# A change to a kernel

A Trainium2 kernel in Tile. Each change is traced through the code before it is run; then its result is given, and at the end why.

## The inputs

The reference program's inputs, by name, type and shape:

~~~text
x: float32 [8, 100, 512]
ctx_1024: float32 [8, 722, 512]
L0_attn_Wi: float32 [512, 512]
L0_attn_bi: float32 [512]
L0_attn_Wg: float32 [512, 512]
L0_attn_bg: float32 [512]
L0_attn_Wo: float32 [512, 512]
L0_attn_bo: float32 [512]
L0_xattn_gamma_media: float32 [512]
L0_xattn_beta_media: float32 [512]
L0_xattn_gamma_lat: float32 [512]
L0_xattn_beta_lat: float32 [512]
L0_xattn_Wq: float32 [512, 1024]
L0_xattn_bq: float32 [1024]
L0_xattn_Wkv: float32 [512, 2048]
L0_xattn_bkv: float32 [2048]
L0_xattn_Wo: float32 [1024, 512]
L0_xattn_bo: float32 [512]
L0_ffn_Wr: float32 [512, 8]
L0_ffn_br: float32 [8]
L0_ffn_W1: float32 [8, 512, 2048]
L0_ffn_W2: float32 [8, 2048, 512]
~~~

## The kernel

This version passes the check below.

~~~python
from contextlib import ExitStack
import concourse.bass as bass
import concourse.tile as tile
from concourse import mybir
from concourse.masks import make_identity
from concourse._compat import with_exitstack
F32 = mybir.dt.float32
FR = mybir.dt.float32r
F16 = mybir.dt.float16
I32 = mybir.dt.int32
U32 = mybir.dt.uint32
AF = mybir.ActivationFunctionType
ALU = mybir.AluOpType
AX = mybir.AxisListType
PSUM = bass.MemoryType.PSUM
DRAM = bass.MemoryType.DRAM
P = 128
B, TQ, D = 8, 100, 512
NT = B * TQ
KD = D // P
M = 722
S = M + TQ
NKT = 7
H, DH = 8, 128
INNER = H * DH
NE, FF = 8, 2048
EPS = 1e-5
SCALE = DH ** -0.5
ROWS = H * TQ
MANUAL = {mybir.EngineType.PE, mybir.EngineType.DVE, mybir.EngineType.Activation}
class Kern:
    def __init__(self, ctx, tc, io):
        self.tc, self.nc, self.io = tc, tc.nc, io
        nc = tc.nc
        self.const = ctx.enter_context(tc.tile_pool(name="const", bufs=1))
        self.dram = ctx.enter_context(tc.tile_pool(name="scratch", bufs=1, space=DRAM))
        self.ps = ctx.enter_context(tc.tile_pool(name="ps", bufs=2, space=PSUM))
        self.small = ctx.enter_context(tc.tile_pool(name="small", bufs=4))
        self.ident = self.const.tile([P, P], F32, name="ident")
        make_identity(nc, self.ident)
        self.nw = 0
        self.mhalf = self.const.tile([P, 8], F32, name="mhalf")
        nc.gpsimd.memset(self.mhalf, -0.5)
    def pools(self, st):
        return lambda n, bufs, side="left": st.enter_context(
            self.tc.tile_pool(name=n, bufs=bufs, side=side, reuse_waits="tile"))
    def big(self, name):
        return self.ps.tile([P, 2, 512], F32, tag="big", name=name)
    def acc(self, name):
        return self.ps.tile([P, 512], F32, tag="acc", name=name)
    def tr(self, name):
        return self.ps.tile([P, 4, P], F32, tag="tr", name=name)
    def split(self, hi, lo, src):
        self.nc.scalar.copy(hi, src)
        self.nc.vector.tensor_tensor(lo, src, hi.bitcast(F32), ALU.subtract)
    def mm3(self, out, pairs):
        n = len(pairs)
        for i, ((ah, al), (bh, bl)) in enumerate(pairs):
            self.nc.tensor.matmul(out, al, bh, start=(i == 0), stop=False)
            self.nc.tensor.matmul(out, ah, bl, start=False, stop=False)
            self.nc.tensor.matmul(out, ah, bh, start=False, stop=(i == n - 1))
    def rows_bcast(self, pool, src, n, parts, name):
        t = pool.tile([parts, n], F32, name=name)
        self.nc.sync.dma_start(t, src.rearrange("(o n) -> o n", o=1).to_broadcast([parts, n]))
        return t
    def rstd(self, out, var, n, parts):
        self.nc.vector.tensor_scalar(out, var, EPS, None, ALU.add)
        self.nc.gpsimd.tensor_tensor(out, out, self.mhalf[:parts, :n], ALU.pow)
    def stats(self, mv, src, parts):
        st = self.small.tile([P, 6], F32, tag="st", name="st")
        self.nc.vector.bn_stats(st[:parts], src)
        self.nc.vector.bn_aggr(mv, st[:parts])
    def norm(self, out, src, parts, act=False):
        mv = self.small.tile([P, 2], F32, tag="mv", name="mv")[:parts]
        r = self.small.tile([P, 1], F32, tag="r", name="r")[:parts]
        self.stats(mv, src, parts)
        self.rstd(r, mv[:, 1:2], 1, parts)
        if act:
            self.nc.vector.scalar_tensor_tensor(mv[:, 0:1], mv[:, 0:1], -1.0, r, ALU.mult, ALU.mult)
            self.nc.scalar.activation(out, src, AF.Identity, bias=mv[:, 0:1], scale=r)
        else:
            self.nc.vector.tensor_scalar(out, src, mv[:, 0:1], r, ALU.subtract, ALU.mult)
    def norm_affine(self, out, src, g, b, parts):
        mv = self.small.tile([P, 2], F32, tag="mv", name="mv")[:parts]
        r = self.small.tile([P, 1], F32, tag="r", name="r")[:parts]
        self.stats(mv, src, parts)
        self.rstd(r, mv[:, 1:2], 1, parts)
        self.nc.vector.scalar_tensor_tensor(out, src, mv[:, 0:1], g, ALU.subtract, ALU.mult)
        self.nc.vector.scalar_tensor_tensor(out, out, r, b, ALU.mult, ALU.add)
    def transpose_split(self, hi, lo, src, parts, name):
        t = self.tr(name)
        for k in range(KD):
            self.nc.tensor.transpose(t[:, k, :parts], src[:, k * P:(k + 1) * P], self.ident[:parts, :parts])
        self.split(hi, lo, t[:, :, :parts])
    def weight(self, raws, splits, src, name):
        i = self.nw
        self.nw += 1
        raw = raws[i % len(raws)].tile([P, 4, 512], F32, tag="wraw", name=name + "_raw")
        self.nc.sync.dma_start(raw, src)
        sp = splits[i % len(splits)]
        hi = sp.tile([P, 4, 512], FR, tag="whi", name=name + "_hi")
        lo = sp.tile([P, 4, 512], FR, tag="wlo", name=name + "_lo")
        self.split(hi, lo, raw)
        return hi, lo
    def phase_ab(self, cst):
        nc, tc, io = self.nc, self.tc, self.io
        self.x1d = self.dram.tile([B, TQ, D], F32, name="x1d")
        self.lnd = self.dram.tile([2, B, TQ, D], F32, name="lnd")
        self.lntd = self.dram.tile([2, B, P, KD, TQ], F32, name="lntd")
        self.qpd = [self.dram.tile([P, KD, 4, ROWS], F32, name=f"qpd{i}") for i in range(2)]
        with ExitStack() as st:
            pool = self.pools(st)
            one, t2, wp = pool("ab1", 1), pool("abt", 3), pool("abw", 3)
            a2s, ast = st.enter_context(ExitStack()), st.enter_context(ExitStack())
            a2 = self.pools(a2s)("a2", 2, "right")
            wa = self.pools(ast)("wa", 1, "right")
            def col(src, n, name):
                t = one.tile([P, n], F32, name=name)
                nc.scalar.dma_start(t, src.rearrange("(t p) -> p t", p=P), allow_slow_non_contiguous=True)
                return t
            def piece(w, et, name):
                raw = wp.tile([P, KD, 256], F32, tag="wraw", name=name + "_raw")
                nc.sync.dma_start(raw, io[w][:, et * 256:(et + 1) * 256].rearrange("(k p) e -> p k e", p=P))
                t = [wa.tile([P, KD, 256], FR, name=f"{name}_{i}") for i in range(2)]
                nc.scalar.copy(t[0], raw)
                (nc.gpsimd if name == "wg0" else nc.vector).tensor_tensor(t[1], raw, t[0].bitcast(F32), ALU.subtract)
                return t
            def weight(src, name):
                hi = wp.tile([P, 4, 512], FR, tag="whi", name=name + "_hi")
                lo = wp.tile([P, 4, 512], FR, tag="wlo", name=name + "_lo")
                for i in range(2):
                    raw = wp.tile([P, 2, 512], F32, tag="wraw", name=f"{name}_raw{i}")
                    k = slice(2 * i, 2 * i + 2)
                    nc.sync.dma_start(raw, src[:, k, :])
                    self.split(hi[:, k, :], lo[:, k, :], raw)
                return hi, lo
            xnT = [one.tile([P, KD, NT], FR, tag=f"T{i}", name=f"xnT{i}") for i in range(2)]
            def load_x(p):
                x = a2.tile([TQ, 2, D], F32, tag="x", name=f"x{p}")
                nc.sync.dma_start(x, io["x"][2 * p:2 * p + 2].rearrange("b t d -> t b d"))
                return x
            def norm_x(p, x):
                for j in range(2):
                    b = 2 * p + j
                    xn = a2.tile([TQ, D], F32, tag="xn", name=f"xn{b}")
                    self.norm(xn, x[:, j, :], TQ, act=p > 1)
                    c = slice(b * TQ, (b + 1) * TQ)
                    self.transpose_split(xnT[0][:, :, c], xnT[1][:, :, c], xn, TQ, f"xnp{b}")
            xs = [load_x(0), load_x(1)]
            bg, bi = col(io["bg"], 4, "bg"), col(io["bi"], 4, "bi")
            norm_x(0, xs[0])
            wg = [piece("WgT", 0, "wg0")]
            wi = [piece("WiT", 0, "wi0")]
            norm_x(1, xs[1])
            wg.append(piece("WgT", 1, "wg1"))
            wi.append(piece("WiT", 1, "wi1"))
            xs = [load_x(2), load_x(3)]
            wo = weight(io["WoT"].rearrange("(k p) e -> p k e", p=P), "wo")
            bq = col(io["bq"], H, "bq")
            bo = self.rows_bcast(one, io["bo"], D, TQ, "bo")
            gl = self.rows_bcast(one, io["gl"], D, TQ, "gl")
            bl = self.rows_bcast(one, io["bl"], D, TQ, "bl")
            self.gm = self.rows_bcast(self.const, io["gm"], D, P, "gm")
            self.bm = self.rows_bcast(self.const, io["bm"], D, P, "bm")
            hT = [[t2.tile([P, 2, NT], FR, tag=f"h{i}", name=f"hT{i}_{p}") for i in range(2)] for p in range(2)]
            def gates(hf, et):
                c = slice(hf * 400, hf * 400 + 400)
                e = slice(et % 2 * P, (et % 2 + 1) * P)
                pt = self.big(f"ug{hf}{et}")
                for i, w in ((1, wg[et // 2]), (0, wi[et // 2])):
                    self.mm3(pt[:, i, :400], [((w[0][:, k, e], w[1][:, k, e]), (xnT[0][:, k, c], xnT[1][:, k, c])) for k in range(KD)])
                g = a2.tile([P, 2, 400], F32, tag="g", name=f"g{hf}{et}")
                g, u = g[:, 0, :], g[:, 1, :]
                nc.scalar.activation(g, pt[:, 1, :400], AF.Sigmoid, bias=bg[:, et:et + 1])
                nc.vector.tensor_scalar(u, g, -1.0, 1.0, ALU.mult, ALU.add)
                nc.vector.scalar_tensor_tensor(u, pt[:, 0, :400], bi[:, et:et + 1], u, ALU.add, ALU.mult)
                nc.vector.memset(g.rearrange("p (b t) -> p b t", t=TQ)[:, :, 0:1], 0.0)
                h = a2.tile([P, 400], F32, tag="h", name=f"h{hf}{et}")
                nc.vector.tensor_tensor_scan(h, g, u, 0.0, ALU.mult, ALU.add)
                t = hT[et // 2]
                self.split(t[0][:, et % 2, c], t[1][:, et % 2, c], h)
            lnT = []
            def latents(b):
                if not lnT:
                    lnT.extend(one.tile([P, KD, NT], FR, tag=f"T{i}", name=f"lnT{i}") for i in range(2))
                c = slice(b * TQ, (b + 1) * TQ)
                x = a2.tile([TQ, D], F32, tag="xr", name=f"xr{b}")
                nc.sync.dma_start(x, io["x"][b])
                nc.gpsimd.tensor_tensor(x, x, bo, ALU.add)
                o = self.acc(f"o{b}")
                self.mm3(o[:TQ], [((hT[k // 2][0][:, k % 2, c], hT[k // 2][1][:, k % 2, c]), (wo[0][:, k, :], wo[1][:, k, :])) for k in range(KD)])
                nc.vector.tensor_tensor(x, x, o[:TQ], ALU.add)
                nc.sync.dma_start(self.x1d[b], x)
                y = a2.tile([TQ, D], F32, tag="y", name=f"lat{b}")
                self.norm(y, x, TQ, act=True)
                self.norm_affine(y, y, gl, bl, TQ)
                return y
            def latents2(b, y):
                c = slice(b * TQ, (b + 1) * TQ)
                self.transpose_split(lnT[0][:, :, c], lnT[1][:, :, c], y, TQ, f"lnp{b}")
                t0 = a2.tile([TQ, D], FR, tag="ln0", bufs=1, name=f"ln0_{b}")
                t1 = a2.tile([TQ, D], FR, tag="ln1", bufs=1, name=f"ln1_{b}")
                nc.scalar.copy(t0, y)
                nc.gpsimd.tensor_tensor(t1, y, t0.bitcast(F32), ALU.subtract)
                for i, t in ((0, t0), (1, t1)):
                    nc.sync.dma_start(self.lnd[i, b], t.bitcast(F32))
                    nc.sync.dma_start(self.lntd[i, b], lnT[i][:, :, c].bitcast(F32))
            wqk = {}
            qTs = {}
            def qk_weights(hh):
                cw = slice(hh * 512, hh * 512 + 512)
                wqk[hh] = (weight(io["Wq"][:, cw].rearrange("(k p) e -> p k e", p=P), f"wq{hh}"),
                           weight(io["WkT"][cw, :].rearrange("(h p) d -> p h d", p=P), f"wk{hh}"))
            def q_heads(hp, hf):
                if hf == 0:
                    qTs[hp] = [t2.tile([P, 2, NT], FR, tag=f"h{i}", name=f"qT{i}_{hp}") for i in range(2)]
                c = slice(hf * 400, hf * 400 + 400)
                w = wqk[hp // 2][0]
                pt = self.big(f"q{hp}_{hf}")
                for j in range(2):
                    e = slice((2 * hp + j) % 4 * P, ((2 * hp + j) % 4 + 1) * P)
                    self.mm3(pt[:, j, :400], [((w[0][:, k, e], w[1][:, k, e]), (lnT[0][:, k, c], lnT[1][:, k, c])) for k in range(KD)])
                for j in range(2):
                    h = 2 * hp + j
                    nc.scalar.activation(qTs[hp][0][:, j, c], pt[:, j, :400], AF.Identity, bias=bq[:, h:h + 1])
                    nc.vector.scalar_tensor_tensor(qTs[hp][1][:, j, c], pt[:, j, :400], bq[:, h:h + 1], qTs[hp][0][:, j, c].bitcast(F32), ALU.add, ALU.subtract)
            def q_keys(hp, hf):
                c = slice(hf * 400, hf * 400 + 400)
                w, q = wqk[hp // 2][1], qTs[hp]
                for dt in range(KD):
                    d = slice(dt * P, (dt + 1) * P)
                    if dt % 2:
                        pt = [self.acc(f"qp{hp}{dt}{hf}{j}") for j in range(2)]
                    else:
                        pt = self.big(f"qp{hp}{dt}{hf}")
                        pt = [pt[:, j, :] for j in range(2)]
                    stg = sp.tile([P, 4, 2, TQ], F32, tag="s", name=f"stg{hp}{dt}{hf}")
                    for j in range(2):
                        h = (2 * hp + j) % 4
                        self.mm3(pt[j][:, :400], [((w[0][:, h, d], w[1][:, h, d]), (q[0][:, j, c], q[1][:, j, c]))])
                    for j in range(2):
                        eng = nc.scalar.copy if j else nc.vector.tensor_copy
                        eng(stg[:, :, j, :], pt[j][:, :400].rearrange("p (b q) -> p b q", q=TQ))
                    nc.sync.dma_start(self.qpd[hf][:, dt, :, hp * 200:(hp + 1) * 200], stg.rearrange("p b j q -> p b (j q)"))
            gates(0, 0)
            gates(0, 1)
            norm_x(2, xs[0])
            gates(0, 2)
            norm_x(3, xs[1])
            gates(0, 3)
            ys = {}
            for b in range(4):
                gates(1, b)
                if b > 1:
                    latents2(b - 2, ys[b - 2])
                ys[b] = latents(b)
            ast.close()
            sp = pool("stg", 5)
            qk_weights(0)
            ys[4] = latents(4)
            latents2(2, ys[2])
            ys[5] = latents(5)
            latents2(3, ys[3])
            q_heads(0, 0)
            ys[6] = latents(6)
            latents2(4, ys[4])
            ys[7] = latents(7)
            q_heads(1, 0)
            latents2(5, ys[5])
            q_keys(0, 0)
            latents2(6, ys[6])
            q_keys(1, 0)
            latents2(7, ys[7])
            a2s.close()
            self.media(cst)
            self.load(0)
            q_heads(0, 1)
            q_heads(1, 1)
            q_keys(0, 1)
            qk_weights(1)
            q_heads(2, 0)
            self.prep(0, 0)
            q_keys(1, 1)
            self.prep(0, 1)
            q_heads(2, 1)
            self.prep(0, 2)
            q_keys(2, 0)
            self.prep(0, 3)
            q_heads(3, 0)
            self.prep(0, 4)
            q_keys(2, 1)
            self.prep(0, 5)
            q_heads(3, 1)
            q_keys(3, 0)
            q_keys(3, 1)
    def media(self, cst):
        pool = self.pools(cst)
        self.rawp, self.xta = pool("craw", 8, "right"), pool("cxta", 1, "right")
        self.raws, self.xts = {}, {}
    def load_rows(self, b):
        for kt in range(6):
            n = min(P, M - kt * P)
            self.raws[b, kt] = self.rawp.tile([P, D], F32, tag="raw", name=f"raw{b}_{kt}")
            self.nc.sync.dma_start(self.raws[b, kt][:n], self.io["ctx"][b, kt * P:kt * P + n, :])
    def load_latents(self, b):
        self.xts[b] = [(self.xtb if b % 2 else self.xta).tile([P, KD, S], FR, tag=f"xt{i}", name=f"xt{i}_{b}") for i in range(2)]
        for i in range(2):
            self.nc.sync.dma_start(self.xts[b][i][:, :, M:].bitcast(F32), self.lntd[i, b])
    def load(self, b):
        self.load_latents(b)
        self.load_rows(b)
    def media_norm(self, b, kt):
        n = min(P, M - kt * P)
        x = self.raws[b, kt][:n]
        self.norm_affine(x, x, self.gm[:n], self.bm[:n], n)
    def media_turn(self, b, kt):
        n = min(P, M - kt * P)
        c = slice(kt * P, kt * P + n)
        self.transpose_split(self.xts[b][0][:, :, c], self.xts[b][1][:, :, c], self.raws[b, kt][:n], n, f"xp{b}_{kt}")
    def prep(self, b, kt):
        self.media_norm(b, kt)
        self.media_turn(b, kt)
    def phase_c(self, cst):
        nc, tc, io = self.nc, self.tc, self.io
        self.otd = [self.dram.tile([P, KD, 4, ROWS], F32, name=f"otd{i}") for i in range(2)]
        with ExitStack() as st:
            pool = self.pools(st)
            ap = pool("ca", 2, "right")
            self.xtb, qp, two, xnp, one = pool("cxtb", 1), pool("cq", 3), pool("c2", 2), pool("cxn", 9), pool("c1", 1)
            self.init_slots(one)
            groups = [(0, (128, 128)), (256, (128, 128)), (512, (128, 128, 32))]
            raws, xts, xns = self.raws, self.xts, {}
            def keys(b, kt):
                if kt == 6:
                    n = S - 6 * P
                    t = xnp.tile([P, D], FR, tag="x6", bufs=2, name=f"x6_{b}")
                    nc.gpsimd.memset(t[32:64].bitcast(F32), 0.0)
                    for i in range(2):
                        nc.sync.dma_start(t[64 * i:64 * i + n].bitcast(F32), self.lnd[i, b, 6 * P - M:])
                    xns[b, kt] = t
                    return
                t = [xnp.tile([P, D], FR, tag=f"xn{i}", name=f"xn{i}_{b}_{kt}") for i in range(2)]
                xns[b, kt] = t
                n = min(P, M - kt * P)
                nc.scalar.copy(t[0][:n], raws[b, kt][:n])
                if kt == 5:
                    for i in range(2):
                        nc.sync.dma_start(t[i][n:].bitcast(F32), self.lnd[i, b, :P - n])
            def keys_low(b, kt):
                if kt < 6:
                    n = min(P, M - kt * P)
                    t = xns[b, kt]
                    nc.vector.tensor_tensor(t[1][:n], raws.pop((b, kt))[:n], t[0][:n].bitcast(F32), ALU.subtract)
            def queries(u):
                b, (r0, rows) = u // 3, groups[u % 3]
                n = sum(rows)
                raw = qp.tile([P, KD, 288], F32, tag="qraw", bufs=2, name=f"qraw{u}")
                nc.sync.dma_start(raw[:, :, :n], self.qpd[b // 4][:, :, b % 4, r0:r0 + n])
                t = qp.tile([P, KD, 576], FR, tag="q", name=f"q_{u}")
                nc.scalar.copy(t[:, :, :n], raw[:, :, :n])
                nc.vector.tensor_tensor(t[:, :, 320:], raw[:, :, :256], t[:, :, :256].bitcast(F32), ALU.subtract)
                if n > 256:
                    nc.vector.tensor_tensor(t[:, :, 288:320], raw[:, :, 256:], t[:, :, 256:288].bitcast(F32), ALU.subtract)
                return t
            class Rows:
                def __init__(me, u, j, at):
                    me.u, me.j, me.at, me.n = u, j, at, groups[u % 3][1][j]
                    me.c = slice(j * P, j * P + me.n)
                def products(me):
                    u, j, n, q, xt = me.u, me.j, me.n, qs[me.u], xts[me.u // 3]
                    sp = self.big(f"s{u}_{j}")
                    for i, (k0, k1) in enumerate(((0, 512), (512, S))):
                        o = sp[:n, i, :k1 - k0]
                        if n == P:
                            self.mm3(o, [((q[:, k, j * P:j * P + P], q[:, k, 320 + j * P:320 + j * P + P]), (xt[0][:, k, k0:k1], xt[1][:, k, k0:k1])) for k in range(KD)])
                        else:
                            both = sp[:2 * n, i, :k1 - k0]
                            nc.tensor.matmul(both, q[:, 0, 256:320], xt[0][:, 0, k0:k1], start=True, stop=False)
                            for k in range(KD):
                                nc.tensor.matmul(o, q[:, k, 256:288], xt[1][:, k, k0:k1], start=False, stop=False)
                            for k in range(1, KD):
                                nc.tensor.matmul(both, q[:, k, 256:320], xt[0][:, k, k0:k1], start=False, stop=(k == KD - 1))
                    me.s = sp.rearrange("p a c -> p (a c)")[:, :S]
                    me.a = ap.tile([P, 886], F32, tag="a", name=f"a{u}_{j}")
                    nc.gpsimd.memset(me.a[:n, S:832], 0.0)
                def fold(me):
                    n = me.n
                    nc.scalar.copy(me.a[:n, :S], me.s[n:2 * n])
                    nc.vector.tensor_tensor(me.a[:n, :S], me.s[:n], me.a[:n, :S], ALU.add)
                    me.s = me.a[:, :S]
                def max(me):
                    n = me.n
                    me.mx = self.small.tile([P, 1], F32, tag="mx", name="mx")[:n]
                    me.sm = self.small.tile([P, 1], F32, tag="sm", name="sm")[:n]
                    nc.vector.tensor_reduce(me.mx, me.s[:n], AX.X, ALU.max)
                    nc.vector.tensor_scalar(me.mx, me.mx, -SCALE, None, ALU.mult)
                def exp(me):
                    nc.scalar.activation(me.a[:me.n, :S], me.s[:me.n], AF.Exp, bias=me.mx, scale=SCALE, accum_out=me.sm)
                def divide(me):
                    n, a = me.n, me.a
                    nc.vector.reciprocal(me.sm, me.sm)
                    nc.scalar.mul(a[:n, :S], a[:n, :S], me.sm)
                    nc.gpsimd.tensor_copy(a[:n, 832:], a[:n, 6 * P:S])
                def softmax(me):
                    me.max()
                    me.exp()
                    me.divide()
                def turn(me, k0, k1):
                    n = me.n
                    me.t = self.tr(f"at{me.u}_{me.j}_{k0}")
                    if n < P:
                        me.t = me.t.rearrange("p k n -> p (k n)")[:, :NKT * n].rearrange("p (k n) -> p k n", n=n)
                    for k in range(k0, k1):
                        kp = min(P, 886 - k * P)
                        nc.tensor.transpose(me.t[:kp, k - k0, :n], me.a[:n, k * P:k * P + kp], self.ident[:n, :n])
                def put(me, k0, k1, off=0):
                    kp = min(P, 886 - k0 * P)
                    at = me.at
                    self.split(at[0][:kp, k0:k1, me.c], at[1][:kp, k0:k1, me.c], me.t[:kp, off:off + k1 - k0, :me.n])
                def turn_put(me, k0, k1):
                    me.turn(k0, k1)
                    me.put(k0, k1)
            class Values:
                def __init__(me, u, at):
                    me.u, me.at, me.b, me.n = u, at, u // 3, sum(groups[u % 3][1])
                    me.ot = two.tile([P, KD, 288], F32, tag="ot", name=f"ot{u}")
                    me.o = {}
                def products(me, dt):
                    at, n = me.at, me.n
                    d = slice(dt * P, (dt + 1) * P)
                    o = me.o[dt] = self.acc(f"o{me.u}_{dt}")[:, :n]
                    for kt in range(6):
                        x = xns[me.b, kt]
                        nc.tensor.matmul(o, x[1][:, d], at[0][:, kt, :n], start=(kt == 0), stop=False)
                        nc.tensor.matmul(o, x[0][:, d], at[1][:, kt, :n], start=False, stop=False)
                        nc.tensor.matmul(o, x[0][:, d], at[0][:, kt, :n], start=False, stop=False)
                    x = xns[me.b, 6]
                    nc.tensor.matmul(o, x[:118, d], at[0][:118, 6, :n], start=False, stop=False)
                    nc.tensor.matmul(o, x[:54, d], at[1][:54, 6, :n], start=False, stop=True)
                def copy(me, dt):
                    (nc.scalar.copy if dt % 2 else nc.vector.tensor_copy)(me.ot[:, dt, :me.n], me.o[dt])
                    if dt == KD - 1:
                        r0 = groups[me.u % 3][0]
                        nc.sync.dma_start(self.otd[me.b // 4][:, :, me.b % 4, r0:r0 + me.n], me.ot[:, :, :me.n])
            class Nothing:
                def products(me, dt):
                    pass
                copy = products
            class Norms:
                def __init__(me, u):
                    b = u // 3 + 1
                    me.tiles = [(raws[b, kt], min(P, M - kt * P)) for kt in range(u % 3 * 2, u % 3 * 2 + 2)] if b < B else []
                def stats(me):
                    if not me.tiles:
                        return
                    me.mv = self.small.tile([P, 2, 2], F32, tag="mv2", name="mv2")
                    me.r = self.small.tile([P, 2], F32, tag="r2", name="r2")
                    st = self.small.tile([P, 2, 6], F32, tag="st2", name="st2")
                    n = min(n for x, n in me.tiles)
                    for i, (x, n) in enumerate(me.tiles):
                        nc.vector.bn_stats(st[:n, i, :], x[:n])
                    for i, (x, n) in enumerate(me.tiles):
                        nc.vector.bn_aggr(me.mv[:n, i, :], st[:n, i, :])
                    if n == P:
                        self.rstd(me.r, me.mv[:, :, 1], 2, P)
                    else:
                        for i, (x, n) in enumerate(me.tiles):
                            self.rstd(me.r[:n, i:i + 1], me.mv[:n, i, 1:2], 1, n)
                def center(me):
                    for i, (x, n) in enumerate(me.tiles):
                        nc.vector.scalar_tensor_tensor(x[:n], x[:n], me.mv[:n, i, 0:1], self.gm[:n], ALU.subtract, ALU.mult)
                def scale(me):
                    for i, (x, n) in enumerate(me.tiles):
                        nc.vector.scalar_tensor_tensor(x[:n], x[:n], me.r[:n, i:i + 1], self.bm[:n], ALU.mult, ALU.add)
            def turn_media(u, i):
                b = u // 3 + 1
                if b < B:
                    self.media_turn(b, u % 3 * 2 + i)
            def unit(u, v, norm):
                b = u // 3
                if u % 3 == 0 and b + 1 < B:
                    self.load_latents(b + 1)
                if (u + 1) % 3 == 0 and b + 2 < B:
                    self.load_rows(b + 2)
                self.fill_slots(u)
                at = [two.tile([P, NKT, 288], FR, tag=f"at{i}", name=f"at{i}_{u}") for i in range(2)]
                r = [Rows(u, j, at) for j in range(len(groups[u % 3][1]))]
                kts = ((0, 1, 2), (3, 4, 5, 6), ())[u % 3]
                for kt in kts:
                    keys(b, kt)
                if u + 1 < 3 * B:
                    qs[u + 1] = queries(u + 1)
                norm.scale()
                norm = Norms(u + 1)
                r[0].products()
                r[0].softmax()
                for kt in kts:
                    keys_low(b, kt)
                r[1].products()
                if len(r) == 2:
                    r[0].turn(0, 4)
                    r[1].max()
                    r[0].put(0, 4)
                    r[1].exp()
                    r[0].turn_put(4, 6)
                    r[1].divide()
                    v.products(0)
                    r[0].turn_put(6, 7)
                    v.copy(0)
                    norm.stats()
                    v.products(1)
                    r[1].turn_put(0, 4)
                    v.copy(1)
                    r[1].turn_put(4, 6)
                    norm.center()
                    v.products(2)
                    v.copy(2)
                    r[1].turn_put(6, 7)
                    turn_media(u, 0)
                    v.products(3)
                    v.copy(3)
                else:
                    r[1].softmax()
                    r[0].turn_put(0, 4)
                    r[2].products()
                    r[0].turn_put(4, 6)
                    r[2].fold()
                    r[2].max()
                    v.products(0)
                    r[0].turn_put(6, 7)
                    r[2].exp()
                    v.copy(0)
                    r[1].turn_put(0, 4)
                    norm.stats()
                    v.products(1)
                    r[2].divide()
                    v.copy(1)
                    r[1].turn_put(4, 6)
                    norm.center()
                    v.products(2)
                    r[1].turn_put(6, 7)
                    v.copy(2)
                    turn_media(u, 0)
                    v.products(3)
                    v.copy(3)
                    r[2].turn(0, 7)
                    r[2].put(0, 6)
                    r[2].put(6, 7, 6)
                turn_media(u, 1)
                return at, norm
            qs = {0: queries(0)}
            v = Nothing()
            self.load_rows(1)
            norm = Norms(0)
            norm.stats()
            norm.center()
            with tc.manual_schedule(engines=MANUAL):
                for u in range(3 * B):
                    at, norm = unit(u, v, norm)
                    v = Values(u, at)
                for dt in range(KD):
                    v.products(dt)
                    v.copy(dt)
    def init_slots(self, one):
        nc = self.nc
        W, NO = D + 4, 6
        self.xsd = self.dram.tile([NE * P, W], F32, name="xsd")
        self.xod = self.dram.tile([NO * P, W], F32, name="xod")
        empty = one.tile([P, W], F32, name="empty")
        nc.gpsimd.memset(empty, 0.0)
        nc.gpsimd.memset(empty[:, D + 2:D + 3].bitcast(U32), 4 * NT)
        self.empty = empty
    def fill_slots(self, i):
        if i < NE:
            self.nc.sync.dma_start(self.xsd[i * P:(i + 1) * P, :], self.empty)
        elif i < NE + 6:
            self.nc.sync.dma_start(self.xod[(i - NE) * P:(i - NE + 1) * P, :], self.empty)
    def phase_de(self):
        nc, tc, io = self.nc, self.tc, self.io
        NO, W = 6, D + 4
        self.x2d = self.dram.tile([NT, D], F32, name="x2d")
        with ExitStack() as st:
            pool = self.pools(st)
            raws, splits = [], []
            for i in range(4):
                if i < 2:
                    raws.append(pool(f"er{i}", 1))
                splits.append(pool(f"es{i}", 1))
            one = pool("e1", 1)
            self.nw = 0
            eo = one.tile([1, NO], I32, name="eo")
            nov = one.tile([1, 1], I32, name="nov")
            xs = one.tile([TQ, B, W], F32, name="xs")
            slot = one.tile([TQ, B], U32, name="slot")
            self.oslot = one.tile([TQ, B], U32, name="oslot")
            wp = (raws, splits)
            more = st.enter_context(ExitStack())
            self.dense(wp, xs, slot, eo, nov, more)
            self.experts(wp, xs, slot, eo, nov)
    def dense(self, wp, xs, slot, eo, nov, more):
        nc, tc, io = self.nc, self.tc, self.io
        W, NO = D + 4, 6
        with ExitStack() as st:
            pool = self.pools(st)
            orp, op = self.pools(more)("dor", 2, "right"), self.pools(more)("dop", 2, "right")
            d1, two, small = pool("d1", 1), pool("d2", 2), self.small
            def loads(hf, hp):
                raw = orp.tile([P, KD, 4, 200], F32, tag="oraw", name=f"oraw{hf}{hp}")
                nc.sync.dma_start(raw, self.otd[hf][:, :, :, hp * 200:(hp + 1) * 200])
                return raw
            def value_weight(i):
                return self.weight(*wp, io["Wv"][:, i * 512:(i + 1) * 512].rearrange("(k p) e -> p k e", p=P), f"wv{i}")
            def out_weight(i):
                return self.weight(*wp, io["Wox"][i * 512:(i + 1) * 512, :].rearrange("(h p) d -> p h d", p=P), f"wox{i}")
            raws = {(0, 0): loads(0, 0), (0, 1): loads(0, 1)}
            wv, wo = [value_weight(0), value_weight(1)], []
            bv = d1.tile([P, H], F32, name="bv")
            nc.sync.dma_start(bv, io["bv"].rearrange("(t p) -> p t", p=P), allow_slow_non_contiguous=True)
            wr = d1.tile([P, KD, NE], F32, name="wr")
            nc.sync.dma_start(wr, io["Wr"].rearrange("(k p) e -> p k e", p=P), allow_slow_non_contiguous=True)
            box = self.rows_bcast(d1, io["box"], D, TQ, "box")
            br = self.rows_bcast(d1, io["br"], NE, TQ, "br")
            iot = d1.tile([TQ, NE], F32, name="iot")
            nc.gpsimd.iota(iot, [[1, NE]], base=0, channel_multiplier=0, allow_small_or_imprecise_dtypes=True)
            tok = d1.tile([TQ, B], U32, name="tok")
            nc.gpsimd.iota(tok, [[TQ, B]], base=0, channel_multiplier=1)
            for i in (1, 2):
                nc.gpsimd.tensor_copy(xs[:, :, D + i].bitcast(U32), tok)
            nc.gpsimd.memset(xs[:, :, D + 3], 0.0)
            tri = d1.tile([TQ, TQ], F16, name="tri")
            ones = d1.tile([TQ, TQ], F16, name="ones")
            nc.gpsimd.memset(ones, 1.0)
            nc.gpsimd.affine_select(tri, ones, [[1, TQ]], ALU.is_ge, 0.0, base=0, channel_multiplier=-1)
            oh = d1.tile([TQ, B, NE], F16, name="oh")
            cum = d1.tile([TQ, B + 1, NE], F16, name="cum")
            nc.vector.memset(cum[:, 0, :], 0.0)
            t8 = lambda n, dt=F32: d1.tile([TQ, 8], dt, name=n)
            eid, rank = t8("eid"), t8("rank")
            ovs = {}
            V = nc.vector
            def values(hf, h):
                hp, j = h // 2, h % 2
                if j == 0:
                    ovs[hf, hp] = [two.tile([P, 2, 400], FR, tag=f"ov{i}", bufs=6, name=f"ov{i}_{hf}{hp}") for i in range(2)]
                    n = 4 * hf + hp + 1
                    if 1 < n < 8:
                        raws[n // 4, n % 4] = loads(n // 4, n % 4)
                    if h in (4, 6) and hf == 0:
                        wo.append(out_weight(h // 2 - 2))
                e = slice(h % 4 * P, (h % 4 + 1) * P)
                w, ov = wv[h // 4], ovs[hf, hp]
                t = [op.tile([P, KD, 4, TQ], FR, tag=f"ot{i}", name=f"ots{i}_{hf}{h}") for i in range(2)]
                self.split(t[0], t[1], raws[hf, hp][:, :, :, j * TQ:(j + 1) * TQ])
                a = self.big(f"ov{hf}{h}")[:, 0, :400]
                f = [y.rearrange("p k b q -> p k (b q)") for y in t]
                self.mm3(a, [((w[0][:, k, e], w[1][:, k, e]), (f[0][:, k, :], f[1][:, k, :])) for k in range(KD)])
                nc.scalar.activation(ov[0][:, j, :], a, AF.Identity, bias=bv[:, h:h + 1])
                V.scalar_tensor_tensor(ov[1][:, j, :], a, bv[:, h:h + 1], ov[0][:, j, :].bitcast(F32), ALU.add, ALU.subtract)
            def project(b, between=()):
                ov = [ovs[b // 4, i] for i in range(4)]
                c = slice(b % 4 * TQ, (b % 4 + 1) * TQ)
                x = two.tile([TQ, D], F32, tag="x1", name=f"x1_{b}")
                nc.sync.dma_start(x, self.x1d[b])
                nc.gpsimd.tensor_tensor(x, x, box, ALU.add)
                a = self.big(f"ox{b}")[:TQ, 0, :]
                between = list(between)
                for h in range(H):
                    t, w = ov[h // 2], wo[h // 4]
                    for i, (m, n) in enumerate(((1, 0), (0, 1), (0, 0))):
                        nc.tensor.matmul(a, t[m][:, h % 2, c], w[n][:, h % 4, :], start=(h == i == 0), stop=(h == H - 1 and i == 2))
                    if h >= 3 and between:
                        between.pop(0)()
                for f in between:
                    f()
                V.tensor_tensor(x, x, a, ALU.add)
                nc.sync.dma_start(self.x2d[b * TQ:(b + 1) * TQ, :], x)
                self.norm(xs[:, b, :D], x, TQ)
            xrT = {}
            def turn(b):
                y = xs[:, b, :D]
                t = self.tr(f"xr{b}")
                for k in range(KD):
                    nc.tensor.transpose(t[:, k, :TQ], y[:, k * P:(k + 1) * P], self.ident[:TQ, :TQ])
                xrT[b] = two.tile([P, KD, TQ], F32, tag="xrT", name=f"xrT{b}")
                nc.scalar.copy(xrT[b], t[:, :, :TQ])
            def route(b):
                lg = self.acc(f"lg{b}")[:TQ, :NE]
                for k in range(KD):
                    nc.tensor.matmul(lg, xrT[b][:, k, :], wr[:, k, :], start=(k == 0), stop=(k == KD - 1))
                pr = small.tile([TQ, NE], F32, tag="pr", name="pr")
                V.tensor_tensor(pr, lg, br, ALU.add)
                nc.scalar.activation(pr, pr, AF.Sigmoid)
                m8 = small.tile([TQ, 8], F32, tag="m8", name="m8")
                i8 = small.tile([TQ, 8], U32, tag="i8", name="i8")
                V.max_with_indices(m8, i8, pr)
                V.tensor_copy(eid[:, b:b + 1], i8[:, 0:1])
                V.tensor_scalar(oh[:, b, :], iot, eid[:, b:b + 1], None, ALU.is_equal)
                V.tensor_tensor(cum[:, b + 1, :], cum[:, b, :], oh[:, b, :], ALU.add)
                nc.gpsimd.tensor_copy(xs[:, b, D:D + 1], m8[:, 0:1])
            def place(b):
                pk = self.acc(f"pk{b}")[:TQ, :NE]
                nc.tensor.matmul(pk, tri, oh[:, b, :], start=True, stop=False)
                nc.tensor.matmul(pk, ones, cum[:, b, :], start=False, stop=True)
                junk = small.tile([TQ, NE], F32, tag="junk", name="junk")
                far = small.tile([TQ, 1], F32, tag="far", name="far")
                r = rank[:, b:b + 1]
                V.scalar_tensor_tensor(junk, pk, -1.0, oh[:, b, :], ALU.add, ALU.mult, accum_out=r)
                V.tensor_scalar(far, r, float(P), 65536.0, ALU.is_ge, ALU.mult)
                V.scalar_tensor_tensor(far, eid[:, b:b + 1], float(P), far, ALU.mult, ALU.add)
                V.tensor_tensor(slot[:, b:b + 1], far, r, ALU.add)
                nc.gpsimd.indirect_dma_start(
                    out=self.xsd[:, :], out_offset=bass.IndirectOffsetOnAxis(ap=slot[:, b:b + 1], axis=0),
                    in_=xs[:, b, :], in_offset=None, bounds_check=NE * P - 1, oob_is_err=False)
            for h in range(H):
                values(0, h)
            steps = lambda b: [lambda: turn(b), lambda: None, lambda: route(b), lambda: None, lambda: place(b)]
            for b in range(4):
                project(b, steps(b - 1) if b else ())
                values(1, b)
            values(1, 4)
            turn(3)
            values(1, 5)
            route(3)
            values(1, 6)
            place(3)
            values(1, 7)
            more.close()
            wp[0].extend(self.pools(more)(f"er{2 + i}", 1, "right") for i in range(6))
            self.nw = 4
            for b in range(4, B):
                project(b, steps(b - 1) if b > 4 else ())
            for f in steps(B - 1):
                f()
            tot = self.acc("total")[:TQ, :NE]
            nc.tensor.matmul(tot, ones, cum[:, B, :], start=True, stop=True)
            sel = d1.tile([TQ, B, NE], F32, name="sel")
            ri, k, nb, nbi, inc, base, bt, one8, far8 = t8("ri", I32), t8("kk"), t8("nb"), t8("nbi", I32), t8("inc"), t8("base"), t8("bt"), t8("one8"), t8("far8")
            V.memset(one8, 1.0)
            V.tensor_scalar(nbi, tot, float(P - 1), None, ALU.add)
            V.tensor_scalar(nbi, nbi, 7, None, ALU.logical_shift_right)
            V.tensor_copy(nb, nbi)
            V.tensor_scalar(nb, nb, -1.0, 0.0, ALU.add, ALU.max)
            V.tensor_tensor_scan(inc, one8, nb, 0.0, ALU.mult, ALU.add)
            c6 = d1.tile([1, NO, NE], F32, name="c6")
            nc.gpsimd.iota(c6, [[1, NO], [0, NE]], base=0, channel_multiplier=0, allow_small_or_imprecise_dtypes=True)
            V.tensor_tensor(c6, inc[0:1].rearrange("p (o e) -> p o e", o=1).to_broadcast([1, NO, NE]), c6, ALU.is_le)
            ef = d1.tile([1, NO], F32, name="ef")
            V.tensor_reduce(ef, c6, AX.X, ALU.add)
            V.tensor_scalar(eo, ef, float(NE - 1), None, ALU.min)
            V.tensor_copy(nov, inc[0:1, NE - 1:NE])
            V.tensor_tensor(base, inc, nb, ALU.subtract)
            V.tensor_copy(ri, rank)
            V.tensor_scalar(ri, ri, 7, None, ALU.logical_shift_right)
            V.tensor_copy(k, ri)
            V.tensor_tensor(sel, oh, base.rearrange("p (o e) -> p o e", o=1).to_broadcast([TQ, B, NE]), ALU.mult)
            V.tensor_reduce(bt, sel, AX.X, ALU.add)
            V.scalar_tensor_tensor(bt, bt, float(P), rank, ALU.mult, ALU.add)
            V.tensor_scalar(far8, k, 0.0, 65536.0, ALU.is_equal, ALU.mult)
            V.scalar_tensor_tensor(bt, bt, -float(P), far8, ALU.add, ALU.add)
            oslot = self.oslot
            V.tensor_copy(oslot, bt)
    def experts(self, wp, xs, slot, eo, nov):
        nc, tc, io = self.nc, self.tc, self.io
        W = D + 4
        with ExitStack() as st:
            pool = self.pools(st)
            two, three = pool("x2", 2), pool("x3", 3)
            loaded = {}
            def begin(i):
                x = two.tile([P, W], F32, tag="xb", name=f"xb{i}")
                src = self.xsd[i * P:(i + 1) * P, :] if i < NE else self.xod[(i - NE) * P:(i - NE + 1) * P, :]
                nc.sync.dma_start(x, src)
                ids = x.bitcast(U32)
                res = two.tile([P, D], F32, tag="res", name=f"res{i}")
                nc.gpsimd.indirect_dma_start(
                    out=res, out_offset=None, in_=self.x2d[:, :],
                    in_offset=bass.IndirectOffsetOnAxis(ap=ids[:, D + 1:D + 2], axis=0))
                xT = [two.tile([P, KD, P], FR, tag=f"bT{j}", name=f"bT{j}_{i}") for j in range(2)]
                self.transpose_split(xT[0], xT[1], x[:, :D], P, f"bx{i}")
                return x, ids, res, xT
            def block(i, e, st, nxt):
                x, ids, res, xT = st
                w1 = io["W1"][e] if isinstance(e, int) else io["W1"][bass.ds(e, 1)].rearrange("o d f -> (o d) f")
                w2 = io["W2"][e] if isinstance(e, int) else io["W2"][bass.ds(e, 1)].rearrange("o d f -> (o d) f")
                hT, hs, out = {}, {}, None
                def turn(c):
                    t = [two.tile([P, 4, P], FR, tag=f"hT{c}{j}", bufs=1, name=f"hT{j}_{i}_{c}") for j in range(2)]
                    self.transpose_split(t[0], t[1], hs[c], P, f"hx{i}_{c}")
                    hT[c] = t
                for c in range(4):
                    w = self.weight(*wp, w1[:, c * 512:(c + 1) * 512].rearrange("(k p) f -> p k f", p=P), f"w1_{i}_{c}")
                    if c % 2 == 0:
                        a2 = self.big(f"h{i}_{c}")
                    a = a2[:, c % 2, :]
                    self.mm3(a, [((xT[0][:, k, :], xT[1][:, k, :]), (w[0][:, k, :], w[1][:, k, :])) for k in range(KD)])
                    hs[c] = three.tile([P, 512], F32, tag="h", name=f"h{i}_{c}")
                    nc.scalar.activation(hs[c], a, AF.Gelu)
                    if c:
                        turn(c - 1)
                    if c == 2 and nxt is not None:
                        out = begin(nxt)
                y = self.acc(f"y{i}")
                for c in range(4):
                    w = self.weight(*wp, w2[c * 512:(c + 1) * 512, :].rearrange("(k p) d -> p k d", p=P), f"w2_{i}_{c}")
                    if c == 1:
                        turn(3)
                    for k in range(4):
                        ah, al, bh, bl = hT[c][0][:, k, :], hT[c][1][:, k, :], w[0][:, k, :], w[1][:, k, :]
                        nc.tensor.matmul(y, al, bh, start=(c == k == 0), stop=False)
                        nc.tensor.matmul(y, ah, bl, start=False, stop=False)
                        nc.tensor.matmul(y, ah, bh, start=False, stop=(c == k == 3))
                nc.vector.scalar_tensor_tensor(res, y, x[:, D:D + 1], res, ALU.mult, ALU.add)
                nc.gpsimd.indirect_dma_start(
                    out=io["out"][:, :], out_offset=bass.IndirectOffsetOnAxis(ap=ids[:, D + 2:D + 3], axis=0),
                    in_=res, in_offset=None, bounds_check=NT - 1, oob_is_err=False)
                return out
            sp = [mybir.EngineType.SP]
            expert = lambda j: nc.values_load(eo[0:1, j:j + 1], engines=sp, min_val=0, max_val=NE - 1)
            st = begin(0)
            for i in range(NE + 2):
                if i == 1:
                    for b in range(B):
                        nc.gpsimd.indirect_dma_start(
                            out=self.xod[:, :], out_offset=bass.IndirectOffsetOnAxis(ap=self.oslot[:, b:b + 1], axis=0),
                            in_=xs[:, b, :], in_offset=None, bounds_check=6 * P - 1, oob_is_err=False)
                st = block(i, i if i < NE else expert(i - NE), st, i + 1 if i < NE + 1 else None)
            more = nc.values_load(nov[0:1, 0:1], min_val=0, max_val=6)
            with tc.If(more > 2):
                for j in range(2, 6):
                    block(NE + j, expert(j), begin(NE + j), None)
@with_exitstack
def kernel_body(ctx: ExitStack, tc: tile.TileContext, io):
    k = Kern(ctx, tc, io)
    with ExitStack() as cst:
        k.phase_ab(cst)
        k.phase_c(cst)
    k.phase_de()
    return k
def kernel(**inputs):
    import numpy as np
    import concourse.bacc as bacc
    from concourse.bass_utils import run_bass_kernel_spmd
    a = {k: np.asarray(v) for k, v in inputs.items()}
    wkv = a["L0_xattn_Wkv"]
    host = {
        "x": a["x"], "ctx": a["ctx_1024"],
        "WiT": a["L0_attn_Wi"].T, "bi": a["L0_attn_bi"],
        "WgT": a["L0_attn_Wg"].T, "bg": a["L0_attn_bg"],
        "WoT": a["L0_attn_Wo"].T, "bo": a["L0_attn_bo"],
        "gm": a["L0_xattn_gamma_media"], "bm": a["L0_xattn_beta_media"],
        "gl": a["L0_xattn_gamma_lat"], "bl": a["L0_xattn_beta_lat"],
        "Wq": a["L0_xattn_Wq"], "bq": a["L0_xattn_bq"],
        "WkT": wkv[:, :INNER].T, "Wv": wkv[:, INNER:], "bv": a["L0_xattn_bkv"][INNER:],
        "Wox": a["L0_xattn_Wo"], "box": a["L0_xattn_bo"],
        "Wr": a["L0_ffn_Wr"], "br": a["L0_ffn_br"],
        "W1": a["L0_ffn_W1"], "W2": a["L0_ffn_W2"],
    }
    nc = bacc.Bacc("TRN2", target_bir_lowering=False, num_devices=1)
    arrays, io = {}, {}
    for name, v in host.items():
        v = np.ascontiguousarray(v)
        arrays["in_" + name] = v
        io[name] = nc.dram_tensor("in_" + name, v.shape, mybir.dt.from_np(v.dtype), kind="ExternalInput").ap()
    io["out"] = nc.dram_tensor("out", (NT, D), F32, kind="ExternalOutput").ap()
    with tile.TileContext(nc) as tc:
        kernel_body(tc, io)
    r = run_bass_kernel_spmd(nc, [arrays], core_ids=[0])
    return r.results[0]["out"].reshape(B, TQ, D)
~~~

## The check

Each version is built for the chip and then run in the instruction-level simulator with its race detector on. The run must end, and the outputs must be finite and agree with the reference within bounds. A version can fail by a data race, a semaphore race, a deadlock, NaN or inf, wrong values, a read of memory that it has not written, or a refusal by the build. The simulator fills memory that was never written with NaN and refuses most reads of bytes that still belong to an earlier tile. Tile gives a tile its slot at its first write; tiles of one tag take their slots in the order in which the code first writes them, while other ready work may be reordered; a deadlock over slots is found when the kernel is built.

## Change 1, to the kernel above

~~~diff
--- before.py
+++ after.py
@@ -497,56 +497,38 @@
                 for kt in kts:
                     keys_low(b, kt)
                 r[1].products()
-                if len(r) == 2:
-                    r[0].turn(0, 4)
-                    r[1].max()
-                    r[0].put(0, 4)
-                    r[1].exp()
-                    r[0].turn_put(4, 6)
-                    r[1].divide()
-                    v.products(0)
-                    r[0].turn_put(6, 7)
-                    v.copy(0)
-                    norm.stats()
-                    v.products(1)
-                    r[1].turn_put(0, 4)
-                    v.copy(1)
-                    r[1].turn_put(4, 6)
-                    norm.center()
-                    v.products(2)
-                    v.copy(2)
-                    r[1].turn_put(6, 7)
-                    turn_media(u, 0)
-                    v.products(3)
-                    v.copy(3)
-                else:
-                    r[1].softmax()
-                    r[0].turn_put(0, 4)
+                r[1].max()
+                r[1].exp()
+                r[1].divide()
+                if len(r) == 3:
                     r[2].products()
-                    r[0].turn_put(4, 6)
                     r[2].fold()
                     r[2].max()
-                    v.products(0)
-                    r[0].turn_put(6, 7)
+                v.products(0)
+                r[0].turn_put(0, 4)
+                r[0].turn_put(4, 6)
+                if len(r) == 3:
                     r[2].exp()
-                    v.copy(0)
-                    r[1].turn_put(0, 4)
-                    norm.stats()
-                    v.products(1)
                     r[2].divide()
-                    v.copy(1)
-                    r[1].turn_put(4, 6)
-                    norm.center()
-                    v.products(2)
-                    r[1].turn_put(6, 7)
-                    v.copy(2)
-                    turn_media(u, 0)
-                    v.products(3)
-                    v.copy(3)
+                v.copy(0)
+                norm.stats()
+                v.products(1)
+                r[0].turn_put(6, 7)
+                r[1].turn_put(0, 4)
+                v.copy(1)
+                norm.center()
+                v.products(2)
+                r[1].turn_put(4, 6)
+                r[1].turn_put(6, 7)
+                v.copy(2)
+                v.products(3)
+                turn_media(u, 0)
+                turn_media(u, 1)
+                v.copy(3)
+                if len(r) == 3:
                     r[2].turn(0, 7)
                     r[2].put(0, 6)
                     r[2].put(6, 7, 6)
-                turn_media(u, 1)
                 return at, norm
             qs = {0: queries(0)}
             v = Nothing()
~~~

### Trace

**Step 1. The diff, hunk by hunk.** There is one hunk, inside `unit` of `phase_c`.
- The two branches `if len(r) == 2` / `else` merge into one sequence with three `if len(r) == 3:` insertions. Tags touched include `big`, `acc` and `tr` in PSUM pool `ps`, 2 slots each; `a` in pool `ca`; `at0`/`at1`; `ot`; `mx`, `sm`.
- `r[1].max()`, `exp()`, `divide()` come directly after `r[1].products()`, ahead of any turn of `r[0]`.
- For three rows, `r[2].products()`, `fold()` and `max()` come ahead of all turns of `r[0]`. Before, `turn_put(0, 4)` came ahead of `products()` and `turn_put(4, 6)` ahead of `fold()`.
- `v.products(0)` comes ahead of `r[0].turn_put(0, 4)` and `(4, 6)`, which run back to back. `r[0].turn_put(6, 7)` comes after `v.products(1)`.
- `r[2].exp()` and `divide()` come after `r[0].turn_put(4, 6)`. `v.products(3)` comes ahead of both `turn_media` calls, with `v.copy(3)` after them.
- No shapes, operands or indices change, and no new names appear.

**Step 2. How order is fixed here.** The loop runs under `tc.manual_schedule(engines=MANUAL)`, with `MANUAL` naming PE, DVE and Activation. Those three queues therefore keep the order of the code, while GpSimd and the DMA queues are left to the scheduler. Per the Trainium skill's PSUM page the ScalarE and VectorE queues are strict FIFO and matmuls complete in program order, so an instruction waiting at the head of one of these queues holds everything behind it.

**Step 3. Two-row units, u = 0 and 1. Can the `acc` or `tr` slots jam?** At u = 0 `v` is `Nothing`, so only `tr` and `big` count.
- `big`: `s0_0` and `s0_1` take the two slots. `r[0].softmax()` reads `s0_0`, and `r[1].exp()` is the last reader of `s0_1`. At u = 1 `s1_0` follows a finished reader.
- `tr`: `turn(0, 4)`, then its put, `turn(4, 6)`, then its put. The third, `turn(6, 7)`, needs the first tile released by `put(0, 4)`. Among the changed lines, on ACT and DVE that put stands behind only `r[1]`'s softmax, which needs `r[1].products()`, already ahead on PE. It proceeds.
- `acc` at u = 1: `products(0)`, `products(1)`, then `products(2)` reuses the slot of `o0_0`, freed by `v.copy(0)`. That copy precedes it in the code and waits only for finished matmuls. `products(3)` follows `copy(1)` in the same way.

Two-row units run through.

**Step 4. Does `turn_media` after `v.products(3)` jam?** `turn_media(u, 0)` and `(u, 1)` each take a `tr` tile and split it at once. The earlier `tr` tiles belong to `r[1].turn_put(4, 6)` and `(6, 7)`, whose puts precede. The input rows were finished by `norm.scale()` at the head of the unit. `v.copy(3)` is delayed behind the media splits, which only holds one `acc` slot longer; the next `products(0)` comes in the following unit. Nothing closes into a cycle here.

**Step 5. Three-row unit, u = 2, `big` slots.** `s2_0` and `s2_1` fill both. `r[2].products()` needs `s2_0` released. Its last reader is `r[0].exp()`, inside `r[0].softmax()`, which is ahead of everything in the hunk. `s2_2` gets its slot.

**Step 6. u = 2, the tag `a`. Who frees a slot for `a2_2`?** The pool is `ap = pool("ca", 2, "right")`, and `me.a = ap.tile([P, 886], F32, tag="a", ...)` is made once per row, so three tiles share two slots. The first write of each is `nc.gpsimd.memset(me.a[:n, S:832], 0.0)` in `products`.
- `a2_0` and `a2_1` take the slots that `a1_0` and `a1_1` leave, both fully turned in u = 1.
- `a2_2` needs the release of `a2_0` or `a2_1`. Releases depend on all readers. The last reader of `a2_0` is the transpose in `r[0].turn(6, 7)`. The readers of `a2_1` end at `r[1].turn(6, 7)`, later still.

So `r[2].fold()`, whose first line is `nc.scalar.copy(me.a[:n, :S], me.s[n:2 * n])`, cannot run on ACT until PE has executed `r[0].turn(6, 7)`.

**Step 7. Can PE reach `r[0].turn(6, 7)` while ACT stands at the fold?** PE order in the new code: `r[2].products`, `v.products(0)`, `r[0].turn(0, 4)`, `r[0].turn(4, 6)`, `v.products(1)`, `r[0].turn(6, 7)`.
- `v.products(0)` and `(1)` need two `acc` slots; the tiles of the previous `Values` were copied in u = 1, or were `Nothing`. Free.
- `turn(0, 4)` takes one `tr` slot and `turn(4, 6)` the other; earlier `tr` tiles were split in u = 1.
- `turn(6, 7)` is the third `tr` tile with `bufs=2`. It needs the tile of `turn(0, 4)` released, whose readers are in `put(0, 4)`: `self.split(...)`, that is `nc.scalar.copy(hi, src)` on ACT, then a subtract on DVE.
- In the code, `r[0].turn_put(0, 4)` now stands after `r[2].fold()`. The ACT copy of the put is therefore queued behind the fold copy, and the DVE subtract behind the fold's `tensor_tensor` and `max`.

The cycle is complete: fold copy (ACT) waits for the slot of `a2_0`; that waits for `turn(6, 7)` (PE); that waits for a `tr` slot; that waits for `put(0, 4)` (ACT), which is behind the fold copy.

**Step 8. Did the old order have the same cycle?** There `r[0].turn_put(0, 4)` and `(4, 6)` both preceded `r[2].fold()`. ACT had finished both puts before standing at the fold, so PE could take a `tr` slot for `turn(6, 7)` and free `a2_0`. The old code leaned on exactly that margin, and the change removes it.

**Step 9. Could any freedom break the cycle?** GpSimd may be reordered, but the memset and fold both need the slot, whichever is first. Tags keep their write order. The `tr` pool has no third slot. The cycle holds at u = 2, 5, 8 and every later three-row unit.

**Step 10. Other faults.** Values and addresses do not change: each `at` slice is still put before `v` of the next unit reads it, and `r[2].put(6, 7, 6)` still follows its turn. No operand changes engine or memory. Nothing else is met first.

**Step 11. Weighing.** One fault stands, and it is certain on every schedule that keeps the manual engines in code order: a slot cycle between `a` and `tr` in the first three-row unit. A deadlock over slots is found when the kernel is built, so the forecast is a deadlock reported there, before any value is computed.

Verdict before the run: it deadlocks (chance of passing: 3 in 100).

### Result

The version deadlocked.

~~~text
DeadlockException: Deadlock detected!
Tile x6_2_3519 (needed by I-3520, InstMemset from kernel.py::337) is waiting for a slot of tag 'x6' of pool 'cxn' (bufs=2); all of that tag's slots are held by x6_0_1977, x6_1_2748.
Tile xt0_3_3262 (needed by I-3264, InstDMACopy from kernel.py::308) is waiting for a slot of tag 'xt0' of pool 'cxtb' (bufs=1); all of that tag's slots are held by xt0_1_1809.
Tile xt1_3_3263 (needed by I-3265, InstDMACopy from kernel.py::308) is waiting for a slot of tag 'xt1' of pool 'cxtb' (bufs=1); all of that tag's slots are held by xt1_1_1810.
Tile raw2_2_2215 (needed by I-2216, InstDMACopy from kernel.py::304) is waiting for a slot of tag 'raw' of pool 'craw' (bufs=8); all of that tag's slots are held by raw1_0_1784, raw1_1_1786, raw1_2_1788, raw1_3_1790, raw1_4_1792, raw1_5_1794, raw2_0_2211, raw2_1_2213.
Tile a2_2_2320 (needed by I-2321, InstMemset from kernel.py::385) is waiting for a slot of tag 'a' of pool 'ca' (bufs=2); all of that tag's slots are held by a2_0_2258, a2_1_2293.
Tile qraw6_2997 (needed by I-2998, InstDMACopy from kernel.py::358) is waiting for a slot of tag 'qraw' of pool 'cq' (bufs=2); all of that tag's slots are held by qraw4_2507, qraw5_2752.
Tile xt0_4_4033 (needed by I-4035, InstDMACopy from kernel.py::308) is waiting for a slot of tag 'xt0' of pool 'cxta' (bufs=1); all of that tag's slots are held by xt0_2_2491.
Tile xt1_4_4034 (needed by I-4036, InstDMACopy from kernel.py::308) is waiting for a slot of tag 'xt1' of pool 'cxta' (bufs=1); all of that tag's slots are held by xt1_2_2492.
Tile at2_0_6_2396 (needed by I-2397, InstMatmult from kernel.py::415) is waiting for a slot of tag 'tr' of pool 'ps' (bufs=2); all of that tag's slots are held by at2_0_0_2349, at2_0_4_2356.
If the tiles on a line above must be live at the same time, raise bufs= for their tag or give some of them another tag.
  line 847, in kernel: with tile.TileContext(nc) as tc:
~~~

## Trying a fix

Step 7 found this fault. In the message, `a2_2` waits on tag `a`, held by `a2_0` and `a2_1`, while `at2_0_6` waits on tag `tr`, held by `at2_0_0` and `at2_0_4`. Both puts must precede `r[2].fold()`; its early `r[2].products()` can stay.

~~~diff
--- before.py
+++ after.py
@@ -503,10 +503,10 @@
                 if len(r) == 3:
                     r[2].products()
-                    r[2].fold()
-                    r[2].max()
                 v.products(0)
                 r[0].turn_put(0, 4)
                 r[0].turn_put(4, 6)
                 if len(r) == 3:
+                    r[2].fold()
+                    r[2].max()
                     r[2].exp()
                     r[2].divide()
~~~

ACT and DVE now finish both puts of `r[0]` before the fold, so `turn(6, 7)` gets a `tr` slot and frees `a2_0`. Ahead of it on PE, `v.products(0)` and `(1)` fit the two `acc` slots without `v.copy(0)`, which now waits behind the fold. `products(2)` comes after that turn. `s2_2` stays in `big` a little longer, but no `big` tile is asked for before the next unit. A hidden later slot cycle is the remaining risk, and a small one. Chance of passing: 93 in 100.

The patched version passed the check.

The run confirms that the build ends without a slot cycle and that the outputs agree with the reference; the patched version was not run on a chip. The patch cures the fault and gives up `r[2].fold()` and `max()` ahead of `r[0]`'s first two turns. "Both puts must precede" is false: `put(0, 4)` alone frees a `tr` slot. By the same count, a third slot for tag `a` would also break the cycle.

## Why change 1 failed

The build's own message gives the rule: a tile waits while all slots of its tag are held. In the kernel before change 1, which passed with two slots for `a`, `r[0].turn_put(0, 4)` and `r[0].turn_put(4, 6)` preceded `r[2].fold()`, so the turn that ends the use of the oldest `a` tile could find its `tr` slot.

On a chip. The build stops while the instructions are being ordered, so no program exists and nothing reaches a chip.

The trace in hindsight. The forecast was right, by the real cause. Step 7 decided it, on step 6's slot count, and both hold. The message bears out both ends of the cycle. It names no Activation instruction, so the link through the blocked fold rests on the code; the patched version, which moves the fold behind the two puts and passes, agrees with it.

Step 8 named the protection; of the two puts there, the first alone frees the slot that the third `tr` tile needs. Step 9's claim for u = 5, 8 and later units was not tested in the failing version, since its build stopped at u = 2. The result settles that ordering freedom on GpSimd does not break the cycle. No second fault was named, and the passing run shows none.

To carry over. When a change moves the evacuation of a PSUM tile behind the first use of a new tile under a manually ordered schedule, count the live tiles of each tag at that point. Then check that the reader which frees the needed slot does not itself wait for a slot whose release is queued later on the blocked engine.
